# A change to a kernel

A Trainium2 kernel in raw Bass. Each change is traced through the code before it is run; then its result is given, and at the end why.

## The inputs

From the reference program:

~~~python
kernel_name = 'mk_audio_tower_d1_tok_audfeat1024_r4_b59509'
~~~

The reference program's inputs, by name, type and shape:

~~~text
x: float32 [64, 1, 750]
L0_tok_w1: float32 [32, 1, 15]
L0_tok_b1: float32 [32]
L0_tok_w2: float32 [64, 32, 7]
L0_tok_b2: float32 [64]
L0_tok_w3: float32 [256, 64, 9]
L0_tok_b3: float32 [256]
L0_tok_w4: float32 [256, 8, 3]
L0_tok_b4: float32 [256]
L0_tok_w5: float32 [256, 256, 1]
L0_tok_b5: float32 [256]
L0_tok_rope_freqs: float32 [8]
L0_tok_norm_w: float32 [256]
L0_attn_w_qkv: float32 [256, 3072]
L0_attn_w_out: float32 [1024, 256]
L0_attn_b_out: float32 [256]
L0_attn_ln_gamma: float32 [256]
L0_attn_ln_beta: float32 [256]
L0_ffn_Wg: float32 [256, 8]
L0_ffn_W1: float32 [8, 256, 512]
L0_ffn_W2: float32 [8, 512, 256]
~~~

## The kernel

This version passes the check below. Parts that the changes do not touch are left out, as marked.

~~~python
from contextlib import ExitStack
import concourse.bass as bass
from concourse import mybir
F32 = mybir.dt.float32
F32R = mybir.dt.float32r
BF16 = mybir.dt.bfloat16
ALU = mybir.AluOpType
ACT = mybir.ActivationFunctionType
AX = mybir.AxisListType
P = 128
CLIPS = 64
FRAMES = 5
DIM = 256
KC = DIM // P
HEADS, HEAD_DIM = 32, 32
INNER = HEADS * HEAD_DIM
HC = INNER // P
EXPERTS, HIDDEN = 8, 512
HK = HIDDEN // P
Q4 = 4
GROUP_CLIPS = 6
GT = GROUP_CLIPS * FRAMES
GROUPS = -(-CLIPS // GROUP_CLIPS)
STACKS = -(-GROUPS // Q4)
SLOTS = STACKS * P
TOK = GROUPS * GT
FULL_GROUPS = CLIPS // GROUP_CLIPS
REST_CLIPS = CLIPS - FULL_GROUPS * GROUP_CLIPS
C1, K1, S1, PAD1 = 32, 15, 8, 7
PER = 4
WINDOW = S1 * (PER - 1) + K1
WINDOW_ROWS = 64
L1 = 94
BLOCKS = 24
C2, K2, PAD2 = 64, 7, 3
L2 = 24
C3, K3, S3, PAD3 = 256, 9, 5, 4
PAIRS = (K3 + 1) // 2
H2_COLS = PAD3 + L2 + 1
BANK = 512
C1_STEP = BANK // CLIPS
C_PARTS = BLOCKS // C1_STEP
PAIR_COUNT = HC // 2
UNITS = STACKS * PAIR_COUNT
DEPTH = 3
SCOLS = 2 * GT
PROJ_BANK = 4
SHARED_PV = 3
OUT_BANK = (7, 3, 0)
TURN_BANK = (7, 7, 7)
UP_BANK = (1, 2, 3, 0)
WARM = (5, 3, 20, 4, 0, 0)
POOL_STORES = (1, 3, 5)
RAW_SLOTS, SPLIT_SLOTS = 4, 3
ECOLS = KC * HIDDEN + HK * DIM
PIECES = 4
PIECE = ECOLS // PIECES
SCALE = float(HEAD_DIM) ** -0.5
PI = 3.14159265358979
TWO_PI_HI, TWO_PI_MID, TWO_PI_LO = 6.28125, 1.9353071693331003e-03, 1.025271e-11
ROUNDER = 12582912.0
LN_EPS, RMS_EPS, ATT_EPS, TOP_EPS = 1e-5, 1e-8, 1e-6, 1e-8
COL_B1, COL_B2, COL_B3, COL_B4, COL_FRAME, COL_FREQ, COL_PHASE, COL_SIGN, SMALL = 0, 1, 2, 4, 6, 7, 39, 71, 103
ROW_NORM, ROW_BOUT, ROW_GAMMA, ROW_BETA, ROW_B5, ROWS = range(6)
def unit_of(u):
    s, p = divmod(u, PAIR_COUNT)
    return s, p, min(Q4, GROUPS - Q4 * s)
def pv_bank(u):
    return 0 if u < SHARED_PV or u == UNITS - 2 else PROJ_BANK
def build(nc, xw, small, w2, w3, w45, rows, consts, w_qkv, w_out, W1, W2, out):
    with ExitStack() as ctx:
        def sb(name, shape, dt=F32, life=ctx):
            return life.enter_context(nc.sbuf_tensor(name, shape, dt))
        def sem(name):
            return ctx.enter_context(nc.semaphore(name))
        with ExitStack() as conv:
            xw_s = sb("xw_s", [WINDOW_ROWS, P + BLOCKS * CLIPS], life=conv)
            w2_s = sb("w2_s", [P, 2, C2], life=conv)
            w3_s = sb("w3_s", [P, PAIRS, C3], life=conv)
            w45_s = sb("w45_s", [P, KC * 3 * P + KC * DIM], life=conv)
            h1 = sb("h1", [P, (BLOCKS + 1) * CLIPS], life=conv)
            h2 = sb("h2", [P, H2_COLS, CLIPS], life=conv)
            h3 = sb("h3", [P, KC, FRAMES + 2, CLIPS], life=conv)
            h4 = sb("h4", [P, KC, SLOTS], life=conv)
        raw = sb("raw", [P, RAW_SLOTS, ECOLS])
        w4_s = w45_s[:, 0:KC * 3 * P].rearrange("p (m j o) -> p m j o", m=KC, j=3)
        w5_s = w45_s[:, KC * 3 * P:].rearrange("p (k o) -> p k o", k=KC)
        sb("conv_rest", [P, 1280])
        with ExitStack() as early:
            qkv_raw = sb("qkv_raw", [P, KC, 3 * INNER], life=early)
        att_hi = sb("att_hi", [P, HC, SLOTS], F32R)
        att_lo = sb("att_lo", [P, HC, SLOTS], F32R)
        with ExitStack() as early:
            qkv_hi = sb("qkv_hi", [P, KC, 3 * INNER], F32R, life=early)
            qkv_lo = sb("qkv_lo", [P, KC, 3 * INNER], F32R, life=early)
        exp_hi = sb("exp_hi", [P, SPLIT_SLOTS, ECOLS], F32R)
        exp_lo = sb("exp_lo", [P, SPLIT_SLOTS, ECOLS], F32R)
        with ExitStack() as early:
            qT = sb("qT", [P, HC, TOK], life=early)
            kT = sb("kT", [P, HC, TOK], life=early)
            v_s = sb("v_s", [P, STACKS, INNER], life=early)
        hid_hi = sb("hid_hi", [P, 2 * HK, SLOTS], F32R)
        hid_lo = sb("hid_lo", [P, 2 * HK, SLOTS], F32R)
# ... lines 104 to 107 left out
        wout_lo = sb("wout_lo", [P, HC, DIM], F32R)
        small_s = sb("small_s", [P, SMALL])
        ones_s = sb("ones_s", [1, P])
        rows_s = sb("rows_s", [P, ROWS, DIM])
# ... lines 112 to 139 left out
        gate_lo = sb("gate_lo", [P, KC, EXPERTS], F32R)
        zeros = sb("zeros", [P, BANK], BF16)
        logit = sb("logit", [P, STACKS, EXPERTS])
        gmax = sb("gmax", [P, STACKS])
        gsum = sb("gsum", [P, STACKS])
        gprob = sb("gprob", [P, STACKS, 16])
        gtop = sb("gtop", [P, STACKS, 8])
        gfind = sb("gfind", [P, STACKS, 8])
        gleft = sb("gleft", [P, STACKS, 16])
        comb = sb("comb", [P, STACKS, EXPERTS])
        ps = ctx.enter_context(nc.psum_tensor("ps", [P, 8, BANK], F32))
        ld_x = [sem(f"ld_x{c}") for c in range(C_PARTS)]
        ld_small, ld_w2, ld_w3, ld_w45 = sem("ld_small"), sem("ld_w2"), sem("ld_w3"), sem("ld_w45")
        ld_rows, ld_consts = sem("ld_rows"), sem("ld_consts")
        ld_qkv = [sem(f"ld_qkv{i}") for i in range(6)]
        ld_raw = [sem(f"ld_raw{i}") for i in range(RAW_SLOTS)]
        pad_zero, end_zero = sem("pad_zero"), sem("end_zero")
        const_ready, prob_zero = sem("const_ready"), sem("prob_zero")
        conv1_mm, conv1_act = sem("conv1_mm"), sem("conv1_act")
        conv2_mm, conv2_act, conv2_up = sem("conv2_mm"), sem("conv2_act"), sem("conv2_up")
        conv3_mm, conv3_act = sem("conv3_mm"), sem("conv3_act")
        conv4_mm, conv4_act = sem("conv4_mm"), sem("conv4_act")
        conv5_mm, conv5_act = sem("conv5_mm"), sem("conv5_act")
        angle, sines, table_ready = sem("angle"), sem("sines"), sem("table_ready")
        gate_split, zeros_ready = sem("gate_split"), sem("zeros_ready")
        rope_part, rope_y = sem("rope_part"), sem("rope_y")
        squares, rstd_var = sem("squares"), sem("rstd_var")
        root = [sem(f"root{i}") for i in range(4)]
        stat_ready = [None] + [sem(f"stat_ready{i}") for i in range(1, 4)]
        mv_ready = [None] + [sem(f"mv_ready{i}") for i in range(1, 4)]
        h_ready = sem("h_ready")
        xn_ready, xT_mm, xT_high, xT_low = sem("xn_ready"), sem("xT_mm"), sem("xT_high"), sem("xT_low")
        raw_low_pool = sem("raw_low_pool")
        qkv_high, qkv_low, qkv_low_pool = sem("qkv_high"), sem("qkv_low"), sem("qkv_low_pool")
        proj_mm, proj_out = sem("proj_mm"), sem("proj_out")
# ... lines 175 to 184 left out
        def v(s, *halves):
            return ("project", [("v", s, half) for half in halves])
        def qk(p, first=0, end=4):
            return ("project", [(kind, hc) for hc in (2 * p, 2 * p + 1) for kind in "qk"][first:end])
        plan = [v(0, 0), ("turn 1", 1), v(0, 1), ("turn 1", 2), qk(0),
                ("scores", 0), qk(1),
# ... lines 191 to 203 left out
        items = [it for what, some in plan if what == "project" for it in some]
        item_at = {it: i for i, it in enumerate(items)}
        def done_before(kind, step):
            return sum(what == kind for what, _ in plan[:plan.index(step)])
        piece_order = [4, 5, 0, 2, 1, 3]
        DVE_LOW = 4
        def piece_of(it):
            if it[0] == "v":
                return 4 + it[2]
            return (0 if it[0] == "q" else 2) + it[1] // 4
        split_after = {u: [] for u in range(UNITS)}
        for n in range(PIECES * (1 + SPLIT_SLOTS)):
            split_after[n if n < PIECES else PIECES + 1 + (n - PIECES) // 2].append(divmod(n, PIECES))
        def for_pool(j, piece):
            return 1 <= j <= SPLIT_SLOTS and piece % 2 == 1
        def low_count(j, pieces, of_pool):
            order = [divmod(n, PIECES) for n in range(PIECES * j + pieces)]
            return sum(for_pool(*it) == of_pool for it in order)
        def steps_of(u):
            at = plan.index(("scores", u))
            end = plan.index(("scores", u + 1)) if u + 1 < UNITS else len(plan)
            return plan[at + 1:end]
        def moving(x, kc, first=0, end=GROUPS):
            return x[:, kc, :].rearrange("p (g t) -> p g t", t=32)[:, first:end, 0:GT]
        def down_at(e, s):
            if e == EXPERTS - 1:
                return ps[:, (6, 7, 0)[s], 0:DIM]
            return ps[:, 4 + 2 * (e % 2) + s // 2, DIM * (s % 2):DIM * (s % 2) + DIM]
        def pads(x):
            g = x.rearrange("p n (g t) -> p n g t", t=32)
            return g[:, :, 0:GROUPS, GT:], g[:, :, GROUPS, :]
        def product(pe, dst, pairs, start=True):
            for i, ((w_hi, w_lo), (x_hi, x_lo)) in enumerate(pairs):
                pe.matmul(dst, w_hi, x_hi, start=(start and i == 0), stop=False)
                pe.matmul(dst, w_hi, x_lo, start=False, stop=False)
                last = pe.matmul(dst, w_lo, x_hi, start=False, stop=(i == len(pairs) - 1))
            return last
        def att_copy(dst, u):
            s, p, quads = unit_of(u)
            base = pv_bank(u)
            d = dst[:, 2 * p:2 * p + 2, P * s:P * (s + 1)].rearrange("p c (q i) -> p q c i", q=Q4)
            a = ps[:, base:base + Q4, 0:SCOLS].rearrange("p q (c t) -> p q c t", t=GT)
            return d[:, 0:quads, :, 0:GT], a[:, 0:quads]
# ... lines 247 to 249 left out
        def _(sp):
            for c in range(C_PARTS):
                a = slice(P + BANK * c if c else 0, P + BANK * (c + 1))
                sp.dma_start(xw_s[:, a], xw[:, a]).then_inc(ld_x[c], 16)
                if c == 0:
                    sp.dma_start(small_s[:], small).then_inc(ld_small, 16)
            sp.dma_start(w2_s[:], w2).then_inc(ld_w2, 16)
            sp.dma_start(w3_s[:], w3).then_inc(ld_w3, 16)
            qkv_v = w_qkv.rearrange("(k p) n -> p k n", p=P)
            def load_qkv(some):
                for i in some:
                    a = slice(BANK * i, BANK * (i + 1))
                    sp.dma_start(qkv_raw[:, :, a], qkv_v[:, :, a]).then_inc(ld_qkv[i], 16)
            load_qkv(piece_order[0:2])
            sp.dma_start(w45_s[:], w45).then_inc(ld_w45, 16)
            sp.dma_start(rows_s[:].rearrange("p a b -> p (a b)"), rows.broadcast_to([P, ROWS * DIM])).then_inc(ld_rows, 16)
            load_qkv(piece_order[2:6])
            sp.dma_start(consts_s[:], consts).then_inc(ld_consts, 16)
            sp.wait_ge(conv5_mm, STACKS)
            for j in range(EXPERTS + 1):
                slot = j % RAW_SLOTS
                if j >= RAW_SLOTS:
                    sp.wait_ge(raw_high, PIECES * (j - RAW_SLOTS + 1))
                    sp.wait_ge(raw_low, low_count(j - RAW_SLOTS, PIECES, False))
                    if j > RAW_SLOTS:
                        sp.wait_ge(raw_low_pool, low_count(j - RAW_SLOTS, PIECES, True))
                if j == 0:
                    sp.dma_start(raw[:, slot, :].rearrange("p (k d) -> p k d", k=HC),
                                 w_out.rearrange("(k p) d -> p k d", p=P)).then_inc(ld_raw[slot], 32)
                    continue
                e = j - 1
                sp.dma_start(raw[:, slot, 0:KC * HIDDEN].rearrange("p (k n) -> p k n", k=KC),
                             W1[e].rearrange("(k p) n -> p k n", p=P)).then_inc(ld_raw[slot], 16)
                sp.dma_start(raw[:, slot, KC * HIDDEN:].rearrange("p (k n) -> p k n", k=HK),
                             W2[e].rearrange("(k p) n -> p k n", p=P)).then_inc(ld_raw[slot], 16)
            for g in range(GROUPS):
                s, q = divmod(g, Q4)
                if g in POOL_STORES:
                    continue
                sp.wait_ge(mixed, STACKS * (EXPERTS - 1) + s + 1)
                n = min(GT, CLIPS * FRAMES - GT * g)
                sp.dma_start(out_rows[GT * g:GT * g + n, :], h[32 * q:32 * q + n, s, :]).then_inc(stored, 16)
            by_pool = len(POOL_STORES)
            sp.wait_ge(stored, 16 * (GROUPS - by_pool))
            sp.wait_ge(stored_pool, 16 * by_pool)
        @block.tensor
        def _(pe):
            def keep_warm(n, bank, columns=BANK):
                for _ in range(n):
                    pe.matmul(ps[:, bank, 0:columns], zeros[:, 0:P], zeros[:, 0:columns], start=True, stop=True)
            pe.wait_ge(zeros_ready, 1)
            keep_warm(WARM[0], 7)
            for c in range(C_PARTS):
                pe.wait_ge(ld_x[c], 16)
                pe.matmul(ps[:, c, :], xw_s[:, 0:P], xw_s[:, P + BANK * c:P + BANK * (c + 1)], start=True, stop=True)\
                  .then_inc(conv1_mm, 1)
            pe.wait_ge(ld_w2, 16)
            pe.wait_ge(pad_zero, 1)
            pe.wait_ge(end_zero, 1)
            for c in range(C_PARTS):
                pe.wait_ge(conv1_act, c + 1)
                for b in range(2):
                    at = (C1_STEP * c + b) * CLIPS
                    mm = pe.matmul(ps[0:C2, 3 + c, :], w2_s[:, b, :], h1[:, at:at + BANK], start=(b == 0), stop=(b == 1))
                mm.then_inc(conv2_mm, 1)
            keep_warm(WARM[1], 7)
            pe.wait_ge(ld_w3, 16)
            pe.wait_ge(pad_zero, 3)
            pe.wait_ge(conv2_act, C_PARTS)
            pe.wait_ge(conv2_up, C_PARTS)
            for m in range(KC):
                for j in range(PAIRS):
                    k = P if 2 * j + 1 < K3 else C2
                    x = h2[0:k, 2 * j:2 * j + S3 * (FRAMES - 1) + 1:S3, :]
                    mm = pe.matmul(ps[:, 6 + m, 0:FRAMES * CLIPS], w3_s[0:k, j, P * m:P * (m + 1)], x,
                                   start=(j == 0), stop=(j == PAIRS - 1))
                mm.then_inc(conv3_mm, 1)
            pe.wait_ge(ld_w45, 16)
            for m in range(KC):
                pe.wait_ge(conv3_act, m + 1)
                for j in range(3):
                    mm = pe.matmul(ps[:, m, 0:FRAMES * CLIPS], w4_s[:, m, j, :], h3[:, m, j:j + FRAMES, :],
                                   start=(j == 0), stop=(j == 2))
                mm.then_inc(conv4_mm, 1)
            pe.wait_ge(const_ready, 1)
            pe.wait_ge(ld_rows, 16)
            for s in range(STACKS):
                pe.matmul(ps[:, 2 + s, 0:DIM], ones_s[:], rows_s[0:1, ROW_B5, :], start=True, stop=False)
            pe.wait_ge(conv4_act, KC)
            for s in range(STACKS):
                for k in range(KC):
                    mm = pe.matmul(ps[:, 2 + s, 0:DIM], h4[:, k, P * s:P * (s + 1)], w5_s[:, k, :],
                                   start=False, stop=(k == KC - 1))
                mm.then_inc(conv5_mm, 1)
            def turn(n, s, bank):
                pe.wait_ge(xn_ready, STACKS * n + s + 1)
                for k in range(KC):
                    mm = pe.transpose(ps[:, bank, P * k:P * (k + 1)], xn[:, s, P * k:P * (k + 1)], ident_s)
                mm.then_inc(xT_mm, 1)
            def split_ready(n):
                pe.wait_ge(xT_high, n)
                pe.wait_ge(xT_low, n)
            def project(some):
                for it in some:
                    i = item_at[it]
                    piece = piece_order.index(piece_of(it)) + 1
                    pe.wait_ge(qkv_high, piece)
                    if piece <= DVE_LOW:
                        pe.wait_ge(qkv_low, piece)
                    else:
                        pe.wait_ge(qkv_low_pool, piece - DVE_LOW)
                    if i >= 4:
                        pe.wait_ge(proj_out, i - 3)
                    bank = PROJ_BANK + i % 4
                    if it[0] == "v":
                        _, s, half = it
                        at = 2 * INNER + half * BANK
                        mm = product(pe, ps[:, bank, :],
                                     [((xT_hi[:, k, P * s:P * (s + 1)], xT_lo[:, k, P * s:P * (s + 1)]),
                                       (qkv_hi[:, k, at:at + BANK], qkv_lo[:, k, at:at + BANK])) for k in range(KC)])
                    else:
                        at = (0 if it[0] == "q" else INNER) + it[1] * P
                        mm = product(pe, ps[:, bank, 0:TOK],
                                     [((qkv_hi[:, k, at:at + P], qkv_lo[:, k, at:at + P]),
                                       (moving(xT_hi, k), moving(xT_lo, k))) for k in range(KC)])
                    mm.then_inc(proj_mm, 1)
            def scores(u):
                s, p, quads = unit_of(u)
# ... lines 378 to 388 left out
                for hcl in range(2):
                    for q in range(quads):
                        g = Q4 * s + q
                        for b in range(Q4):
                            rows_ = slice(32 * b, 32 * b + 32)
                            mm = pe.matmul(ps[32 * q:32 * q + GT, b, GT * hcl:GT * (hcl + 1)],
                                           qT[rows_, 2 * p + hcl, GT * g:GT * (g + 1)],
                                           kT[rows_, 2 * p + hcl, GT * g:GT * (g + 1)],
                                           start=False, stop=True, skip_group_check=True)
                mm.then_inc(score_mm, 1)
            def pv(u):
                s, p, quads = unit_of(u)
# ... lines 401 to 411 left out
                else:
                    pe.wait_ge(att_high, u if u < UNITS - 2 else u - 1)
                    pe.wait_ge(att_low, u if u < UNITS - 2 else u - 1)
                base = pv_bank(u)
                for hcl in range(2):
                    for b in range(Q4):
                        head = 4 * (2 * p + hcl) + b
                        for q in range(quads):
                            mm = pe.matmul(ps[32 * b:32 * b + 32, base + q, GT * hcl:GT * (hcl + 1)],
                                           v_s[32 * q:32 * q + GT, s, 32 * head:32 * head + 32],
                                           probT[32 * q:32 * q + GT, u % DEPTH, 2 * b + hcl, 0:GT],
                                           start=True, stop=True)
                mm.then_inc(pv_mm, 1)
            def out_project(s):
                pe.wait_ge(att_high, PAIR_COUNT * (s + 1))
# ... lines 427 to 446 left out
            for what, arg in plan:
# ... lines 448 to 469 left out
                elif what == "warm":
                    pe.wait_ge(out_read, outs)
                    keep_warm(arg, 7)
            def up(e, first=0, end=GROUPS):
                pe.wait_ge(raw_high, PIECES * (e + 1) + PIECES // 2)
                pe.wait_ge(raw_low, low_count(e + 1, PIECES // 2, False))
# ... lines 476 to 478 left out
                for m in range(HK):
# ... lines 480 to 485 left out
                    for k in range(KC):
                        at = k * HIDDEN + P * m
                        x = [t[:, k, 32 * first:] if last else moving(t, k, first, end) for t in (xT_hi, xT_lo)]
                        pairs.append(((exp_hi[:, slot, at:at + P], exp_lo[:, slot, at:at + P]), x))
                    mm = product(pe, ps[:, UP_BANK[n % 4], GT * first:GT * first + P if last else GT * end], pairs)
                    if end == GROUPS:
                        mm.then_inc(up_mm, 1)
            def gate(s):
                a = slice(P * s, P * (s + 1))
                product(pe, ps[:, 6, EXPERTS * s:EXPERTS * (s + 1)],
                        [((xT_hi[:, k, a], xT_lo[:, k, a]), (gate_hi[:, k, :], gate_lo[:, k, :]))
                         for k in range(KC)]).then_inc(gate_mm, 1)
            def down(e):
# ... lines 499 to 506 left out
                for s in range(STACKS):
                    pairs = []
                    for k in range(HK):
                        at = KC * HIDDEN + k * DIM
                        n = HK * (e % 2) + k
                        pairs.append(((hid_hi[:, n, P * s:P * (s + 1)], hid_lo[:, n, P * s:P * (s + 1)]),
                                      (exp_hi[:, slot, at:at + DIM], exp_lo[:, slot, at:at + DIM])))
                    product(pe, down_at(e, s), pairs).then_inc(down_mm, 1)
            split_ready(STACKS + 2)
# ... lines 516 to 530 left out
                down(e)
        @block.scalar
        def _(act):
            b1 = small_s[:, COL_B1:COL_B1 + 1]
            act.wait_ge(ld_small, 16)
            for c in range(C_PARTS):
                act.wait_ge(conv1_mm, c + 1)
                at, n = (C1_STEP * c + 1) * CLIPS, BANK
                if c == C_PARTS - 1:
                    n = BANK - CLIPS
                    act.activation(h1[0:64, at + n:at + BANK], ps[0:64, c, n:BANK], ACT.Gelu, bias=b1[0:64, :])
                act.activation(h1[:, at:at + n], ps[:, c, 0:n], ACT.Gelu, bias=b1).then_inc(conv1_act, 1)
            act.wait_ge(pad_zero, 2)
            for c in range(C_PARTS):
                act.wait_ge(conv2_mm, c + 1)
                at = PAD3 + C1_STEP * c
                act.activation(h2[0:C2, at:at + C1_STEP, :].rearrange("p a b -> p (a b)"), ps[0:C2, 3 + c, :], ACT.Gelu,
                               bias=small_s[0:C2, COL_B2:COL_B2 + 1]).then_inc(conv2_act, 1)
            act.wait_ge(angle, 8)
            act.activation(table[:], ang[:, 5, :], ACT.Sin).then_inc(sines, 1)
            for m in range(KC):
                act.wait_ge(conv3_mm, m + 1)
                act.activation(h3[:, m, 1:1 + FRAMES, :].rearrange("p a b -> p (a b)"), ps[:, 6 + m, 0:FRAMES * CLIPS],
                               ACT.Gelu, bias=small_s[:, COL_B3 + m:COL_B3 + m + 1]).then_inc(conv3_act, 1)
            act.wait_ge(pad_zero, 4)
            for m in range(KC):
                act.wait_ge(conv4_mm, m + 1)
                bias = small_s[:, COL_B4 + m:COL_B4 + m + 1]
                src = ps[:, m, 0:FRAMES * CLIPS].rearrange("p (t b) -> p b t", t=FRAMES)
                dst = h4[:, m, :].rearrange("p (g i) -> p g i", i=32)
                full = FULL_GROUPS * GROUP_CLIPS
                act.activation(dst[:, 0:FULL_GROUPS, 0:GT].rearrange("p g (b t) -> p g b t", t=FRAMES),
                               src[:, 0:full, :].rearrange("p (g b) t -> p g b t", b=GROUP_CLIPS), ACT.Gelu, bias=bias)
                act.activation(dst[:, FULL_GROUPS, 0:REST_CLIPS * FRAMES].rearrange("p (b t) -> p b t", t=FRAMES),
                               src[:, full:CLIPS, :], ACT.Gelu, bias=bias).then_inc(conv4_act, 1)
            for s in range(STACKS):
                act.wait_ge(conv5_mm, s + 1)
                act.activation(x5[:, s, :], ps[:, 2 + s, 0:DIM], ACT.Gelu).then_inc(conv5_act, 1)
            for s in range(STACKS):
                act.wait_ge(rope_y, s + 1)
                act.activation(xn[:, s, :], ropa[:, s, :], ACT.Square, accum_out=ssq[:, s:s + 1]).then_inc(squares, 1)
            def turned(n, s, bank):
                act.wait_ge(xT_mm, STACKS * n + s + 1)
                src = ps[:, bank, 0:KC * P].rearrange("p (k i) -> p k i", k=KC)
                act.activation(xT_hi[:, :, P * s:P * (s + 1)], src, ACT.Copy).then_inc(xT_high, 1)
            def copy_out(some):
                for it in some:
                    i = item_at[it]
                    act.wait_ge(proj_mm, i + 1)
                    bank = PROJ_BANK + i % 4
                    if it[0] == "v":
                        dst, src = v_s[:, it[1], BANK * it[2]:BANK * (it[2] + 1)], ps[:, bank, :]
                    else:
                        dst, src = (qT if it[0] == "q" else kT)[:, it[1], :], ps[:, bank, 0:TOK]
                    act.activation(dst, src, ACT.Copy).then_inc(proj_out, 1)
            def exponentials(u):
                act.wait_ge(s_shift, u + 1)
                e = prob[:, u % DEPTH, :, 0:GT]
                act.activation(e, e, ACT.Exp, scale=SCALE).then_inc(s_exp, 1)
            def attended(u):
                act.wait_ge(pv_mm, u + 1)
                if u == 0:
                    act.wait_ge(att_zero, 1)
                dst, src = att_copy(att_hi, u)
                act.activation(dst, src, ACT.Copy).then_inc(att_high, 1)
            def split(j, piece):
                act.wait_ge(ld_raw[j % RAW_SLOTS], 32 * (j // RAW_SLOTS + 1))
                if j >= 1:
                    if j <= SPLIT_SLOTS:
                        act.wait_ge(proj_mm, len(items))
                    else:
                        act.wait_ge(down_mm, STACKS * (j - SPLIT_SLOTS))
                a = slice(PIECE * piece, PIECE * (piece + 1))
                dst = wout_hi[:].rearrange("p k d -> p (k d)") if j == 0 else exp_hi[:, (j - 1) % SPLIT_SLOTS, :]
                act.activation(dst[:, a], raw[:, j % RAW_SLOTS, a], ACT.Copy).then_inc(raw_high, 1)
            def follow(steps):
                for what, arg in steps:
                    if what == "project":
                        copy_out(arg)
                    elif what == "turn 1":
                        turned(0, arg, arg)
                    elif what == "pv":
                        attended(arg)
                    elif what == "turn 2":
                        turned(1, arg, TURN_BANK[arg])
# ... lines 616 to 623 left out
            for e in range(EXPERTS):
                for m in range(HK):
                    n = HK * e + m
                    act.wait_ge(up_mm, n + 1)
                    if n >= 2:
                        act.wait_ge(sq_done, n - 1)
                        act.wait_ge(hid_high, n - 1)
                    ahead = TOK if e else 2 * Q4 * GT
                    if e == 0:
                        act.activation(relu[:, n % 2, ahead:].rearrange("p (g t) -> p g t", t=GT),
# ... lines 634 to 638 left out
                        act.wait_ge(down_mm, STACKS * (e - 1))
                    if n == 0:
                        act.wait_ge(pad_zero, 5)
                    dst = hid_hi[:, n % (2 * HK), :].rearrange("p (g t) -> p g t", t=32)[:, 0:GROUPS, 0:GT]
                    act.activation(dst, relu[:, n % 2, :].rearrange("p (g t) -> p g t", t=GT), ACT.Square)\
                       .then_inc(hid_high, 1)
                if e == 0:
                    act.wait_ge(g_step, 3)
                    act.activation(logit[:], logit[:], ACT.Exp).then_inc(g_exp, 1)
                if e >= 1 and e + 3 <= EXPERTS:
                    for piece in range(PIECES):
                        split(e + 3, piece)
        @block.gpsimd
        def _(pool):
            pool.memset(h1[:, 0:CLIPS], 0.0).then_inc(pad_zero, 1)
            pool.memset(h2[:, 0:PAD3, :], 0.0)
            pool.memset(h2[:, PAD3 + L2 - 1:, :], 0.0).then_inc(pad_zero, 1)
            pool.memset(h3[:, :, 0:FRAMES + 2:FRAMES + 1, :], 0.0).then_inc(pad_zero, 1)
            pool.memset(h4[:], 0.0).then_inc(pad_zero, 1)
            pool.memset(ones_s[:], 1.0).then_inc(const_ready, 1)
            pool.memset(power[:], -0.5)
            pool.memset(gprob[:], -1.0)
            pool.memset(gfind[:], -1.0)
            pool.memset(prob[:], 0.0).then_inc(prob_zero, 1)
            for n, i in list(enumerate(piece_order))[DVE_LOW:]:
                a = slice(BANK * i, BANK * (i + 1))
                pool.wait_ge(qkv_high, n + 1)
                pool.tensor_tensor(qkv_lo[:, :, a], qkv_raw[:, :, a], qkv_hi[:, :, a].bitcast(F32), ALU.subtract)\
                    .then_inc(qkv_low_pool, 1)
            n_root = [0]
            def inverse_root(kind, s, src, scale, eps):
                pool.tensor_scalar(var[:, kind, s:s + 1], src, scale, eps, ALU.mult, ALU.add).then_inc(rstd_var, 1)
                n_root[0] += 1
                pool.wait_ge(rstd_var, n_root[0])
                pool.tensor_tensor(rstd[:, kind, s:s + 1], var[:, kind, s:s + 1], power[:, 0:1], ALU.pow)\
                    .then_inc(root[kind], 1)
            def rms_root(s):
                pool.wait_ge(squares, s + 1)
                inverse_root(0, s, ssq[:, s:s + 1], 1.0 / DIM, RMS_EPS)
            def ln_root(kind, s):
                pool.wait_ge(mv_ready[kind], s + 1)
                inverse_root(kind, s, mv[:, kind - 1, s, 1:2], 1.0, ATT_EPS if kind == 2 else LN_EPS)
            rms_root(0)
            rms_root(1)
# ... lines 683 to 688 left out
            pool.tensor_copy(maskk_s[:], maskk_f).then_inc(const_ready, 1)
            pool.wait_ge(qkv_low, DVE_LOW)
            pool.wait_ge(qkv_low_pool, len(piece_order) - DVE_LOW)
            for x in (att_hi, att_lo):
                for pad in pads(x[:].bitcast(F32)):
# ... lines 694 to 697 left out
            def normed(u):
                pool.wait_ge(s_inv, u + 1)
                e = prob[:, u % DEPTH, :, 0:GT]
                pool.tensor_tensor(e, e, ssum[:, u % DEPTH, :, None].broadcast_to([P, Q4 * 2, GT]), ALU.mult)\
                    .then_inc(s_norm, 1)
            def split(j, piece):
                a = slice(PIECE * piece, PIECE * (piece + 1))
                slot = (j - 1) % SPLIT_SLOTS
                pool.wait_ge(raw_high, PIECES * j + piece + 1)
                pool.tensor_tensor(exp_lo[:, slot, a], raw[:, j % RAW_SLOTS, a], exp_hi[:, slot, a].bitcast(F32),
                                   ALU.subtract).then_inc(raw_low_pool, 1)
            for u in range(UNITS):
# ... lines 710 to 714 left out
                for what, arg in steps_of(u):
# ... lines 716 to 721 left out
                    elif what == "clear":
                        pool.wait_ge(pv_mm, UNITS)
                        for x in (hid_hi, hid_lo):
                            for pad in pads(x[:].bitcast(F32)):
                                ms = pool.memset(pad, 0.0)
                        ms.then_inc(pad_zero, 1)
            ln_root(2, 2)
            ln_root(3, 2)
# ... lines 730 to 734 left out
            for g in range(GROUPS):
                s, q = divmod(g, Q4)
                if g in POOL_STORES:
                    pool.wait_ge(mixed, STACKS * (EXPERTS - 1) + s + 1)
                    n = min(GT, CLIPS * FRAMES - GT * g)
                    pool.dma_start(out_rows[GT * g:GT * g + n, :], h[32 * q:32 * q + n, s, :]).then_inc(stored_pool, 16)
        @block.vector
        def _(dve):
            dve.memset(zeros[:], 0.0).then_inc(zeros_ready, 1)
            dve.memset(h1[64:P, BLOCKS * CLIPS:], 0.0).then_inc(end_zero, 1)
            dve.wait_ge(ld_small, 16)
            phase = small_s[:, COL_PHASE:COL_PHASE + 32]
            n_angle = [0]
            def angle_step(ins):
                n_angle[0] += 1
                ins.then_inc(angle, 1)
                dve.wait_ge(angle, n_angle[0])
            angle_step(dve.tensor_scalar(ang[:, 0, :], small_s[:, COL_FREQ:COL_FREQ + 32], small_s[:, COL_FRAME:COL_FRAME + 1], None, ALU.mult))
            angle_step(dve.tensor_tensor(ang[:, 1, :], ang[:, 0, :], phase, ALU.add))
            angle_step(dve.tensor_scalar(ang[:, 2, :], ang[:, 1, :], 1.0 / (2 * PI), ROUNDER, ALU.mult, ALU.add))
            angle_step(dve.tensor_scalar(ang[:, 2, :], ang[:, 2, :], ROUNDER, None, ALU.subtract))
            angle_step(dve.scalar_tensor_tensor(out=ang[:, 3, :], in0=ang[:, 2, :], scalar=-TWO_PI_HI, in1=ang[:, 0, :],
                                                op0=ALU.mult, op1=ALU.add))
            angle_step(dve.scalar_tensor_tensor(out=ang[:, 4, :], in0=ang[:, 2, :], scalar=-TWO_PI_MID, in1=ang[:, 3, :],
                                                op0=ALU.mult, op1=ALU.add))
            angle_step(dve.tensor_tensor(ang[:, 3, :], ang[:, 4, :], phase, ALU.add))
            angle_step(dve.tensor_scalar(ang[:, 5, :], ang[:, 3, :], 3.1415925, -3.1415925, ALU.min, ALU.max))
            def round_qkv(n):
                a = slice(BANK * piece_order[n], BANK * (piece_order[n] + 1))
                dve.wait_ge(ld_qkv[piece_order[n]], 16)
                dve.tensor_copy(qkv_hi[:, :, a], qkv_raw[:, :, a]).then_inc(qkv_high, 1)
            def rest_qkv(n):
                a = slice(BANK * piece_order[n], BANK * (piece_order[n] + 1))
                dve.wait_ge(qkv_high, n + 1)
                dve.tensor_tensor(qkv_lo[:, :, a], qkv_raw[:, :, a], qkv_hi[:, :, a].bitcast(F32), ALU.subtract)\
                   .then_inc(qkv_low, 1)
            def up_half(c):
                dve.wait_ge(conv2_act, c + 1)
                at = PAD3 + C1_STEP * c
                dve.tensor_copy(h2[C2:P, at - 1:at - 1 + C1_STEP, :], h2[0:C2, at:at + C1_STEP, :]).then_inc(conv2_up, 1)
            dve.wait_ge(pad_zero, 2)
            round_qkv(0)
            up_half(0)
            rest_qkv(0)
            up_half(1)
            round_qkv(1)
            up_half(2)
            rest_qkv(1)
            for n in (2, 3):
                round_qkv(n)
                rest_qkv(n)
            dve.wait_ge(sines, 1)
            dve.tensor_tensor(table[:], table[:], small_s[:, COL_SIGN:COL_SIGN + 32], ALU.mult).then_inc(table_ready, 1)
            for n in (4, 5):
                round_qkv(n)
            cos_b, sin_b = (table[:, None, i:i + 16].broadcast_to([P, 16, 16]) for i in (0, 16))
            dve.wait_ge(table_ready, 1)
            def rope_products(s):
                dve.wait_ge(conv5_act, s + 1)
                x, a, b = (t[:, s, :].rearrange("p (h d) -> p h d", d=16) for t in (x5, ropa, ropb))
                dve.tensor_tensor(a, x, cos_b, ALU.mult).then_inc(rope_part, 1)
                for i in range(2):
                    dve.tensor_tensor(b[:, :, i::2], x[:, :, 1 - i::2], sin_b[:, :, i::2], ALU.mult).then_inc(rope_part, 1)
            def rope_sum(s):
                dve.wait_ge(rope_part, 3 * (s + 1))
                dve.tensor_tensor(ropa[:, s, :], ropa[:, s, :], ropb[:, s, :], ALU.add).then_inc(rope_y, 1)
            def rms(s):
                dve.wait_ge(rope_y, s + 1)
                dve.wait_ge(root[0], s + 1)
                dve.scalar_tensor_tensor(out=h[:, s, :], in0=ropa[:, s, :], scalar=rstd[:, 0, s:s + 1],
                                         in1=rows_s[:, ROW_NORM, :], op0=ALU.mult, op1=ALU.mult).then_inc(h_ready, 1)
            def moments(kind, s, src, ready, count):
                dve.wait_ge(ready, count)
                dve.bn_stats(stats[:, s, :], src[:, s, :]).then_inc(stat_ready[kind], 1)
                dve.wait_ge(stat_ready[kind], s + 1)
                dve.bn_aggr(mv[:, kind - 1, s, :], stats[:, s, :]).then_inc(mv_ready[kind], 1)
            def normalize(kind, s):
                dve.wait_ge(root[kind], s + 1)
                dve.wait_ge(mv_ready[kind], s + 1)
                dve.tensor_scalar(xn[:, s, :], h[:, s, :], mv[:, kind - 1, s, 0:1], rstd[:, kind, s:s + 1],
                                  ALU.subtract, ALU.mult).then_inc(xn_ready, 1)
            def turned(n, s, bank):
                dve.wait_ge(xT_high, STACKS * n + s + 1)
                a = slice(P * s, P * (s + 1))
                src = ps[:, bank, 0:KC * P].rearrange("p (k i) -> p k i", k=KC)
                dve.tensor_tensor(xT_lo[:, :, a], src, xT_hi[:, :, a].bitcast(F32), ALU.subtract).then_inc(xT_low, 1)
# ... lines 821 to 841 left out
            def top(u):
                dve.wait_ge(score_mm, u + 1)
                src = ps[:, 0:Q4, 0:SCOLS].rearrange("p b (c t) -> p b c t", t=GT)
                dve.tensor_reduce(smax[:, u % DEPTH].rearrange("p (b c) -> p b c", b=Q4), src, AX.X, ALU.max).then_inc(s_max, 1)
            def shift(u):
                dve.wait_ge(s_max, u + 1)
                if u == 0:
                    dve.wait_ge(prob_zero, 1)
                if u >= DEPTH:
                    dve.wait_ge(s_turn, u - DEPTH + 1)
                src = ps[:, 0:Q4, 0:SCOLS].rearrange("p b (c t) -> p b c t", t=GT)
                m = smax[:, u % DEPTH].rearrange("p (b c) -> p b c", b=Q4)
                dst = prob[:, u % DEPTH].rearrange("p (b c) t -> p b c t", b=Q4)[:, :, :, 0:GT]
                dve.tensor_tensor(dst, src, m[:, :, :, None].broadcast_to([P, Q4, 2, GT]), ALU.subtract).then_inc(s_shift, 1)
            def sums(u):
                dve.wait_ge(s_exp, u + 1)
                dve.tensor_reduce(ssum[:, u % DEPTH], prob[:, u % DEPTH, :, 0:GT], AX.X, ALU.add).then_inc(s_sum, 1)
            def inverse(u):
                dve.wait_ge(s_sum, u + 1)
                dve.reciprocal(ssum[:, u % DEPTH], ssum[:, u % DEPTH]).then_inc(s_inv, 1)
            def turn_probs(u):
                dve.wait_ge(s_norm, u + 1)
                if u >= DEPTH:
                    dve.wait_ge(pv_mm, u - DEPTH + 1)
                dve.transpose(probT[:, u % DEPTH].rearrange("p c t -> p (c t)"),
                              prob[:, u % DEPTH].rearrange("p c t -> p (c t)")).then_inc(s_turn, 1)
            def attended(u):
                dve.wait_ge(att_high, u + 1)
                (dst, src), (hi, _) = att_copy(att_lo, u), att_copy(att_hi, u)
                dve.tensor_tensor(dst, src, hi.bitcast(F32), ALU.subtract).then_inc(att_low, 1)
            def split(j, piece):
                dve.wait_ge(raw_high, PIECES * j + piece + 1)
                a = slice(PIECE * piece, PIECE * (piece + 1))
                if j == 0:
                    dst, hi = wout_lo[:].rearrange("p k d -> p (k d)"), wout_hi[:].rearrange("p k d -> p (k d)")
                else:
                    dst, hi = exp_lo[:, (j - 1) % SPLIT_SLOTS, :], exp_hi[:, (j - 1) % SPLIT_SLOTS, :]
                dve.tensor_tensor(dst[:, a], raw[:, j % RAW_SLOTS, a], hi[:, a].bitcast(F32), ALU.subtract)\
                   .then_inc(raw_low, 1)
            def centred(s):
                out_s = ps[:, OUT_BANK[s], 0:DIM]
                dve.wait_ge(out_mm, s + 1)
                dve.bn_stats(stats[:, s, :], out_s).then_inc(stat_ready[2], 1)
                dve.wait_ge(stat_ready[2], s + 1)
                dve.bn_aggr(mv[:, 1, s, :], stats[:, s, :]).then_inc(mv_ready[2], 1)
                dve.wait_ge(mv_ready[2], s + 1)
                dve.scalar_tensor_tensor(out=ropa[:, s, :], in0=out_s, scalar=mv[:, 1, s, 0:1],
                                         in1=rows_s[:, ROW_GAMMA, :], op0=ALU.subtract, op1=ALU.mult).then_inc(out_read, 1)
            def residual(s):
                dve.wait_ge(out_read, s + 1)
                dve.wait_ge(root[2], s + 1)
                dve.wait_ge(hb_ready, s + 1)
                dve.scalar_tensor_tensor(out=h[:, s, :], in0=ropa[:, s, :], scalar=rstd[:, 2, s:s + 1],
                                         in1=hb[:, s, :], op0=ALU.mult, op1=ALU.add).then_inc(h_ready, 1)
                moments(3, s, h, h_ready, STACKS + s + 1)
# ... lines 897 to 927 left out
                def step(ins):
                    n_gate[0] += 1
                    ins.then_inc(g_step, 1)
                    dve.wait_ge(g_step, n_gate[0])
                def wide(x):
                    return x[:, :, None].broadcast_to([P, STACKS, EXPERTS])
# ... lines 934 to 953 left out
            def low_parts(e):
                for m in range(HK):
                    n = HK * e + m
                    dve.wait_ge(sq_done, n + 1)
                    dve.wait_ge(hid_high, n + 1)
                    if n == 0:
                        dve.wait_ge(pad_zero, 5)
                    hi, lo = (x[:, n % (2 * HK), :].rearrange("p (g t) -> p g t", t=32)[:, 0:GROUPS, 0:GT]
                              for x in (hid_hi, hid_lo))
                    dve.tensor_tensor(lo, sq[:, n % 2, :].rearrange("p (g t) -> p g t", t=GT), hi.bitcast(F32),
                                      ALU.subtract).then_inc(hid_low, 1)
            def mix(e):
                for s in range(STACKS):
                    dve.wait_ge(down_mm, STACKS * e + (s if e == EXPERTS - 1 else max(s, 1)) + 1)
                    if e:
                        dve.wait_ge(mixed, STACKS * (e - 1) + s + 1)
                    dve.scalar_tensor_tensor(out=h[:, s, :], in0=down_at(e, s), scalar=comb[:, s, e:e + 1], in1=h[:, s, :],
                                             op0=ALU.mult, op1=ALU.add).then_inc(mixed, 1)
# ... lines 972 to 981 left out
_OUT = ((CLIPS, FRAMES, DIM), "float32")
def kernel(**inputs):
    import numpy as np
    import concourse.bacc as bacc
    from concourse.bass_utils import run_bass_kernel_spmd
    a = {k: np.ascontiguousarray(v) for k, v in inputs.items()}
    f = np.float32
    arrays = {}
    x = a["x"][:, 0, :]
    padded = np.zeros((CLIPS, PER * S1 * (BLOCKS - 1) + WINDOW + PAD1), f)
    padded[:, PAD1:PAD1 + x.shape[1]] = x
    windows = np.stack([padded[:, PER * S1 * w:PER * S1 * w + WINDOW].T for w in range(BLOCKS)], 1)
    w = np.zeros((WINDOW, PER, C1), f)
    for i in range(PER):
        w[S1 * i:S1 * i + K1, i, :] = a["L0_tok_w1"][:, 0, :].T
    arrays["xw"] = np.zeros((WINDOW_ROWS, P + BLOCKS * CLIPS), f)
    arrays["xw"][:WINDOW] = np.concatenate([w.reshape(WINDOW, P), windows.reshape(WINDOW, BLOCKS * CLIPS)], 1)
    slot = np.arange(P)
    small = np.zeros((P, SMALL), f)
    small[:, COL_FRAME] = slot % 32 % FRAMES
    small[:, COL_PHASE:COL_PHASE + 16] = PI / 2
    small[:, COL_SIGN:COL_SIGN + 32] = np.concatenate([np.ones(16, f), np.tile(np.array([-1.0, 1.0], f), 8)])
    mask_q, mask_k = np.zeros((P, P), f), np.zeros((P, SCOLS), f)
    for b in range(Q4):
        for c in range(GROUP_CLIPS):
            mask_q[32 * b + c] = (slot % 32 < GT) & (slot % 32 // FRAMES == c)
            mask_k[32 * b + c] = np.where(np.arange(SCOLS) % GT // FRAMES == c, 0.0, -2.0 ** 100)
    small[:, COL_B1] = np.tile(a["L0_tok_b1"], PER)
    small[:C2, COL_B2] = a["L0_tok_b2"]
    small[:, COL_B3:COL_B3 + 2] = a["L0_tok_b3"].reshape(KC, P).T
    small[:, COL_B4:COL_B4 + 2] = a["L0_tok_b4"].reshape(KC, P).T
    small[:, COL_FREQ:COL_FREQ + 32] = np.tile(np.repeat(a["L0_tok_rope_freqs"], 2), 2)
    arrays["small"] = small
    w = np.zeros((2, PER, C1, C2), f)
    for j in range(K2):
        at = PER - PAD2 + j
        w[at // PER, at % PER] = a["L0_tok_w2"][:, :, j].T
    arrays["w2"] = w.reshape(2, P, C2).transpose(1, 0, 2)
    w = np.zeros((2 * PAIRS, C2, C3), f)
    w[:K3] = a["L0_tok_w3"].transpose(2, 1, 0)
    arrays["w3"] = w.reshape(PAIRS, P, C3).transpose(1, 0, 2)
    w = np.zeros((P, KC, 3, P), f)
    per_group = a["L0_tok_w4"].shape[1]
    for o in range(DIM):
        first = o % P // per_group * per_group
        w[first:first + per_group, o // P, :, o % P] = a["L0_tok_w4"][o]
    w5 = a["L0_tok_w5"][:, :, 0].T.reshape(KC, P, DIM).transpose(1, 0, 2)
    arrays["w45"] = np.concatenate([w.reshape(P, -1), w5.reshape(P, -1)], 1)
    arrays["rows"] = np.concatenate([a[k] for k in ("L0_tok_norm_w", "L0_attn_b_out", "L0_attn_ln_gamma",
                                                    "L0_attn_ln_beta", "L0_tok_b5")]).reshape(1, ROWS * DIM)
    gate = a["L0_ffn_Wg"].reshape(KC, P, EXPERTS).transpose(1, 0, 2).reshape(P, -1)
    arrays["consts"] = np.concatenate([np.eye(P, dtype=f), mask_q, mask_k, gate], 1)
    arrays["w_qkv"] = a["L0_attn_w_qkv"]
    arrays["w_out"] = a["L0_attn_w_out"]
    arrays["W1"] = a["L0_ffn_W1"]
    arrays["W2"] = a["L0_ffn_W2"]
    nc = bacc.Bacc("TRN2", target_bir_lowering=False, num_devices=1)
    sent, args = {}, []
    for name, value in arrays.items():
        sent[f"in_{name}"] = np.ascontiguousarray(value)
        args.append(nc.dram_tensor(f"in_{name}", value.shape, mybir.dt.from_np(value.dtype), kind="ExternalInput").ap())
    out = nc.dram_tensor("out_tokens", _OUT[0], mybir.dt.from_np(np.dtype(_OUT[1])), kind="ExternalOutput").ap()
# ... lines 1044 to 1046 left out
~~~

## The check

Each version is built for the chip and then run in the instruction-level simulator with its race detector on. The run must end, and the outputs must be finite and agree with the reference within bounds. A version can fail by a data race, a semaphore race, a deadlock, NaN or inf, wrong values, a read of memory that it has not written, or a refusal by the build. The simulator fills memory that was never written with NaN and refuses most reads of bytes that still belong to an earlier tile. The race detector takes semaphore waits and drains, with what follows from them, as order. Queue order serves between TensorE's matmuls and transposes, except in the row-tile case below; on another engine it does not order a compute instruction's write after an earlier compute instruction's read, whatever the distance. It also counts as data races, when nothing orders them, two engines on one PSUM bank and 32-partition quadrant, reads included; two matmuls from different row tiles of one tiling mode into one bank and quadrant; and two Pool instructions in which different Q7 cores both read or both write the same 16 partitions, the cores being counted from each operand's start partition. A wait on an engine's compute instruction covers its earlier compute instructions. Most reads of SBUF or PSUM bytes last written under another tensor's name are refused, padding included.

## Change 1, to the kernel above

~~~diff
--- before.py
+++ after.py
@@ -29,14 +29,14 @@
 C1, K1, S1, PAD1 = 32, 15, 8, 7
 PER = 4
 WINDOW = S1 * (PER - 1) + K1
-WINDOW_ROWS = 64
 L1 = 94
 BLOCKS = 24
 C2, K2, PAD2 = 64, 7, 3
 L2 = 24
 C3, K3, S3, PAD3 = 256, 9, 5, 4
 PAIRS = (K3 + 1) // 2
-H2_COLS = PAD3 + L2 + 1
+H2_COLS = (PAD3 + L2) // 2 + 1
+PARITIES = 2
 BANK = 512
 C1_STEP = BANK // CLIPS
 C_PARTS = BLOCKS // C1_STEP
@@ -74,9 +74,9 @@
         def sem(name):
             return ctx.enter_context(nc.semaphore(name))
         with ExitStack() as conv:
-            xw_s = sb("xw_s", [WINDOW_ROWS, P + BLOCKS * CLIPS], life=conv)
-            w2_s = sb("w2_s", [P, 2, C2], life=conv)
-            w3_s = sb("w3_s", [P, PAIRS, C3], life=conv)
+            xw_s = sb("xw_s", [WINDOW, P + BLOCKS * CLIPS], life=conv)
+            w2_s = sb("w2_s", [P, 3, P], life=conv)
+            w3_s = sb("w3_s", [P, PARITIES, PAIRS, C3], life=conv)
             w45_s = sb("w45_s", [P, KC * 3 * P + KC * DIM], life=conv)
             h1 = sb("h1", [P, (BLOCKS + 1) * CLIPS], life=conv)
             h2 = sb("h2", [P, H2_COLS, CLIPS], life=conv)
@@ -85,7 +85,7 @@
         raw = sb("raw", [P, RAW_SLOTS, ECOLS])
         w4_s = w45_s[:, 0:KC * 3 * P].rearrange("p (m j o) -> p m j o", m=KC, j=3)
         w5_s = w45_s[:, KC * 3 * P:].rearrange("p (k o) -> p k o", k=KC)
-        sb("conv_rest", [P, 1280])
+        sb("conv_rest", [P, 1920])
         with ExitStack() as early:
             qkv_raw = sb("qkv_raw", [P, KC, 3 * INNER], life=early)
         att_hi = sb("att_hi", [P, HC, SLOTS], F32R)
@@ -156,7 +156,7 @@
         pad_zero, end_zero = sem("pad_zero"), sem("end_zero")
         const_ready, prob_zero = sem("const_ready"), sem("prob_zero")
         conv1_mm, conv1_act = sem("conv1_mm"), sem("conv1_act")
-        conv2_mm, conv2_act, conv2_up = sem("conv2_mm"), sem("conv2_act"), sem("conv2_up")
+        conv2_mm, conv2_act = sem("conv2_mm"), sem("conv2_act")
         conv3_mm, conv3_act = sem("conv3_mm"), sem("conv3_act")
         conv4_mm, conv4_act = sem("conv4_mm"), sem("conv4_act")
         conv5_mm, conv5_act = sem("conv5_mm"), sem("conv5_act")
@@ -306,23 +306,28 @@
             pe.wait_ge(ld_w2, 16)
             pe.wait_ge(pad_zero, 1)
             pe.wait_ge(end_zero, 1)
+            h1_blocks = h1[:].rearrange("p (w b) -> p w b", b=CLIPS)
             for c in range(C_PARTS):
                 pe.wait_ge(conv1_act, c + 1)
-                for b in range(2):
-                    at = (C1_STEP * c + b) * CLIPS
-                    mm = pe.matmul(ps[0:C2, 3 + c, :], w2_s[:, b, :], h1[:, at:at + BANK], start=(b == 0), stop=(b == 1))
+                for b in range(3):
+                    at = C1_STEP * c + b
+                    mm = pe.matmul(ps[:, 3 + c, 0:BANK // 2], w2_s[:, b, :], h1_blocks[:, at:at + C1_STEP - 1:2, :],
+                                   start=(b == 0), stop=(b == 2))
                 mm.then_inc(conv2_mm, 1)
             keep_warm(WARM[1], 7)
             pe.wait_ge(ld_w3, 16)
             pe.wait_ge(pad_zero, 3)
             pe.wait_ge(conv2_act, C_PARTS)
-            pe.wait_ge(conv2_up, C_PARTS)
             for m in range(KC):
-                for j in range(PAIRS):
-                    k = P if 2 * j + 1 < K3 else C2
-                    x = h2[0:k, 2 * j:2 * j + S3 * (FRAMES - 1) + 1:S3, :]
-                    mm = pe.matmul(ps[:, 6 + m, 0:FRAMES * CLIPS], w3_s[0:k, j, P * m:P * (m + 1)], x,
-                                   start=(j == 0), stop=(j == PAIRS - 1))
+                dst = ps[:, 6 + m, 0:FRAMES * CLIPS].rearrange("p (t b) -> p t b", b=CLIPS)
+                for odd in range(PARITIES):
+                    for n, j in enumerate((1, 2, 3, 4, 0) if odd else range(PAIRS)):
+                        rows_ = slice(0, C2) if (odd, j) == (0, PAIRS - 1) else slice(C2, P) if (odd, j) == (1, 0) else slice(0, P)
+                        first = S3 * odd // 2 + j
+                        frames = FRAMES // 2 + 1 - odd
+                        mm = pe.matmul(dst[:, odd::2, :], w3_s[rows_, odd, j, P * m:P * (m + 1)],
+                                       h2[rows_, first:first + S3 * (frames - 1) + 1:S3, :],
+                                       start=(n == 0), stop=(n == PAIRS - 1))
                 mm.then_inc(conv3_mm, 1)
             pe.wait_ge(ld_w45, 16)
             for m in range(KC):
@@ -543,9 +548,9 @@
             act.wait_ge(pad_zero, 2)
             for c in range(C_PARTS):
                 act.wait_ge(conv2_mm, c + 1)
-                at = PAD3 + C1_STEP * c
-                act.activation(h2[0:C2, at:at + C1_STEP, :].rearrange("p a b -> p (a b)"), ps[0:C2, 3 + c, :], ACT.Gelu,
-                               bias=small_s[0:C2, COL_B2:COL_B2 + 1]).then_inc(conv2_act, 1)
+                at = (PAD3 + C1_STEP * c) // 2
+                act.activation(h2[:, at:at + C1_STEP // 2, :].rearrange("p a b -> p (a b)"), ps[:, 3 + c, 0:BANK // 2],
+                               ACT.Gelu, bias=small_s[:, COL_B2:COL_B2 + 1]).then_inc(conv2_act, 1)
             act.wait_ge(angle, 8)
             act.activation(table[:], ang[:, 5, :], ACT.Sin).then_inc(sines, 1)
             for m in range(KC):
@@ -651,8 +656,8 @@
         @block.gpsimd
         def _(pool):
             pool.memset(h1[:, 0:CLIPS], 0.0).then_inc(pad_zero, 1)
-            pool.memset(h2[:, 0:PAD3, :], 0.0)
-            pool.memset(h2[:, PAD3 + L2 - 1:, :], 0.0).then_inc(pad_zero, 1)
+            pool.memset(h2[:, 0:PAD3 // 2, :], 0.0)
+            pool.memset(h2[:, H2_COLS - 1:, :], 0.0).then_inc(pad_zero, 1)
             pool.memset(h3[:, :, 0:FRAMES + 2:FRAMES + 1, :], 0.0).then_inc(pad_zero, 1)
             pool.memset(h4[:], 0.0).then_inc(pad_zero, 1)
             pool.memset(ones_s[:], 1.0).then_inc(const_ready, 1)
@@ -768,19 +773,7 @@
                 dve.wait_ge(qkv_high, n + 1)
                 dve.tensor_tensor(qkv_lo[:, :, a], qkv_raw[:, :, a], qkv_hi[:, :, a].bitcast(F32), ALU.subtract)\
                    .then_inc(qkv_low, 1)
-            def up_half(c):
-                dve.wait_ge(conv2_act, c + 1)
-                at = PAD3 + C1_STEP * c
-                dve.tensor_copy(h2[C2:P, at - 1:at - 1 + C1_STEP, :], h2[0:C2, at:at + C1_STEP, :]).then_inc(conv2_up, 1)
-            dve.wait_ge(pad_zero, 2)
-            round_qkv(0)
-            up_half(0)
-            rest_qkv(0)
-            up_half(1)
-            round_qkv(1)
-            up_half(2)
-            rest_qkv(1)
-            for n in (2, 3):
+            for n in range(DVE_LOW):
                 round_qkv(n)
                 rest_qkv(n)
             dve.wait_ge(sines, 1)
@@ -994,8 +987,7 @@
     w = np.zeros((WINDOW, PER, C1), f)
     for i in range(PER):
         w[S1 * i:S1 * i + K1, i, :] = a["L0_tok_w1"][:, 0, :].T
-    arrays["xw"] = np.zeros((WINDOW_ROWS, P + BLOCKS * CLIPS), f)
-    arrays["xw"][:WINDOW] = np.concatenate([w.reshape(WINDOW, P), windows.reshape(WINDOW, BLOCKS * CLIPS)], 1)
+    arrays["xw"] = np.concatenate([w.reshape(WINDOW, P), windows.reshape(WINDOW, BLOCKS * CLIPS)], 1)
     slot = np.arange(P)
     small = np.zeros((P, SMALL), f)
     small[:, COL_FRAME] = slot % 32 % FRAMES
@@ -1007,19 +999,21 @@
             mask_q[32 * b + c] = (slot % 32 < GT) & (slot % 32 // FRAMES == c)
             mask_k[32 * b + c] = np.where(np.arange(SCOLS) % GT // FRAMES == c, 0.0, -2.0 ** 100)
     small[:, COL_B1] = np.tile(a["L0_tok_b1"], PER)
-    small[:C2, COL_B2] = a["L0_tok_b2"]
+    small[:, COL_B2] = np.tile(a["L0_tok_b2"], 2)
     small[:, COL_B3:COL_B3 + 2] = a["L0_tok_b3"].reshape(KC, P).T
     small[:, COL_B4:COL_B4 + 2] = a["L0_tok_b4"].reshape(KC, P).T
     small[:, COL_FREQ:COL_FREQ + 32] = np.tile(np.repeat(a["L0_tok_rope_freqs"], 2), 2)
     arrays["small"] = small
-    w = np.zeros((2, PER, C1, C2), f)
-    for j in range(K2):
-        at = PER - PAD2 + j
-        w[at // PER, at % PER] = a["L0_tok_w2"][:, :, j].T
-    arrays["w2"] = w.reshape(2, P, C2).transpose(1, 0, 2)
-    w = np.zeros((2 * PAIRS, C2, C3), f)
-    w[:K3] = a["L0_tok_w3"].transpose(2, 1, 0)
-    arrays["w3"] = w.reshape(PAIRS, P, C3).transpose(1, 0, 2)
+    w = np.zeros((3, PER, C1, 2, C2), f)
+    for second in range(2):
+        for j in range(K2):
+            at = PER * (1 + second) - PAD2 + j
+            w[at // PER, at % PER, :, second] = a["L0_tok_w2"][:, :, j].T
+    arrays["w2"] = w.reshape(3, P, P).transpose(1, 0, 2)
+    w = np.zeros((PARITIES, 2 * PAIRS, C2, C3), f)
+    for odd in range(PARITIES):
+        w[odd, odd:odd + K3] = a["L0_tok_w3"].transpose(2, 1, 0)
+    arrays["w3"] = w.reshape(PARITIES, PAIRS, P, C3).transpose(2, 0, 1, 3)
     w = np.zeros((P, KC, 3, P), f)
     per_group = a["L0_tok_w4"].shape[1]
     for o in range(DIM):
~~~

### Trace

1. Hunks in order.
- Constants: WINDOW_ROWS goes; H2_COLS = (4+24)//2+1 = 15, was 29; PARITIES = 2.
- Shapes: xw_s [39, 1664], w2_s [128,3,128], w3_s [128,2,5,256], h2 [128,15,64]; conv_rest 1280 to 1920.
- Semaphore conv2_up is removed.
- PE conv2: three matmuls per c into ps[:, 3+c, 0:256], reading strided h1 blocks; the conv2_up wait goes.
- PE conv3: two parity groups into strided views of bank 6+m, with K slices 0:64, 64:128 or 0:128.
- ACT conv2: 128 partitions, 4 columns of h2 per c.
- Pool: h2 memsets on columns 0:2 and 14.
- DVE: up_half and the pad_zero wait go.
- Host: xw unpadded, b2 tiled twice, w2 and w3 relaid.

2. SBUF placement. The conv tensors, in floats per partition, were 1664+128+1280+1280+1600+1856+896+768 = 9472. They are now 1664+384+2560+1280+1600+960+896+768 = 10112. raw is 4×2048 = 8192 and is allocated after the conv scope closes, so conv_rest has to cover the overhang: 8192+1280 = 9472 before, 8192+1920 = 10112 now. Both sums match, so qkv_raw starts clear of h4. Growth is 640×4 = 2560 bytes. Lines 104 to 139 hold allocations that are left out, so the total cannot be formed. The raw loads still follow `sp.wait_ge(conv5_mm, STACKS)`.

3. conv1 with K = 39. `xw_s[:, 0:P]` and the moving slice both span 39 partitions from partition 0, and the DMA fills all 39. A 39-row DMA runs on k = 13 engines and its semaphore still means landed at 16. The 39 rows lie inside the same 64-row strip as before. Nothing unwritten is read.

4. conv2 reads of h1. ACT part c writes blocks 8c+1..8c+8; Pool zeroes block 0. PE reads `h1_blocks[:, at:at + 7:2, :]` with at = 8c+b. For c=0: b=0 gives 0,2,4,6; b=1 gives 1,3,5,7; b=2 gives 2,4,6,8. The highest block is 8c+8, covered by `conv1_act >= c+1`. For c=2, b=2 the blocks are 18..24; block 24 is written on partitions 0:64 by the earlier ACT instruction, which the increment on the later one covers, and on 64:128 by the end_zero memset, which PE awaits. The moving size is 4×64 = 256, equal to `BANK // 2`.

5. conv2 arithmetic. For second=0, at = 1..7 falls in blocks 0 and 1; for second=1, at = 5..11 falls in blocks 1 and 2. Column i of part c thus gives output position 8c+2i on partitions 0:64 and 8c+2i+1 on 64:128. The bias is tiled to match.

6. h2 layout and padding. ACT writes columns at = (4+8c)//2 = 2, 6, 10, four each, so 2..13. Column k holds padded position 2k below and 2k+1 above. Pool zeroes columns 0, 1 and 14, padded positions 0..3 and 28, 29. The old memset began at 27, but ACT overwrote column 27 with output 23 after `pad_zero >= 2`, so real data at 27 is unchanged in meaning. All 15 columns are written on all partitions, and PE waits on `pad_zero >= 3` and `conv2_act >= 3`.

7. conv3 indices. Frame t needs padded positions 5t..5t+8. For odd=0, first = j and frames = 3: columns j, j+5, j+10, at most 14; frame 2i starts at 10i, column 5i. For odd=1, first = 2+j and frames = 2: columns 2+j, 7+j, at most 11; column 2 holds positions 4 and 5, and the shifted weights put tap 0 in the upper half of pair 0, as frame 1 needs. Sizes 192 and 128 match `dst[:, 0::2]` and `dst[:, 1::2]`.

8. Written bits of bank 6+m. Does the second `start=True` spoil the first group? The Trainium skill, "PSUM — Partial Sum Buffer", says a first matmul clears bits, not data, over the bank. The even group has ended with n=4 before the odd group starts, and its columns are not written again. The odd group overwrites its own columns with j=1 and accumulates the rest. The even frames keep their sums.

9. Row tiles inside one bank. The sequence for each m is: even j=0..3 with K=128, even j=4 on rows `slice(0, C2)`, odd j=1..4 with K=128, odd j=0 on rows `slice(C2, P)`. The two K=64 matmuls both have 128 output columns, so they share one tiling mode, one at row tile 0 and one at row tile 64. Both write ps[:, 6+m], all four quadrants. Is anything ordering them? The loop has no wait between them; the only semaphore is `mm.then_inc(conv3_mm, 1)` after the last, and no PE wait or drain stands inside the m loop. Four full-array matmuls lie between them, but that is queue order only, and the check takes queue order between TensorE instructions except across row tiles. It counts two matmuls from different row tiles of one mode into one bank and quadrant as a race. The Trainium skill, "PSUM — Partial Sum Buffer", states that different row tiles may not use one bank at once and that software must synchronise them; guarding goes by bank and quadrant, so the disjoint even and odd columns do not help. The passing version had only the row-0 half tile in these banks. This pair is unordered by any wait, first in bank 6 at m=0.

10. Other writers of bank 7. `keep_warm(WARM[1], 7)` writes with the full array before m=1; these are same-queue matmuls in the full mode and no other engine reads bank 7 until `conv3_mm >= 2`.

11. Waits lost with up_half. DVE loses `pad_zero >= 2` and `conv2_act >= 1..3`. Its remaining steps round_qkv and rest_qkv touch qkv_raw, qkv_hi and qkv_lo, guarded by ld_qkv and qkv_high; these lie outside the conv region per step 2. Counts stay at qkv_high 6 and qkv_low 4 = DVE_LOW. The following `dve.wait_ge(sines, 1)` waits on an ACT instruction after the conv2 activations, so both lost orders are regained before the later DVE work. PE no longer waits on conv2_up, and nothing increments it.

12. Weighing. Layout, counts, indices and values hold in steps 2 to 8 and 10 to 11. One fault stands: the row-0 and row-64 half-tile matmuls of step 9 into bank 6, present on every schedule. The doubt is whether the detector accepts the intervening full-array matmuls as a chain of queue order; the rule as stated names only waits and drains across row tiles. A build refusal over the extra 2560 bytes cannot be judged from the printed lines. The forecast is a data race on PSUM in conv3.

Verdict before the run: it fails with a data race (chance of passing: 36 in 100).

### Result

The version failed with a data race.

~~~text
PsumBankConflict: PSUM bank conflict (core 0): PE WRITE(ps) and the earlier PE WRITE(ps) both use PSUM bank 6, partitions 0-31, and nothing orders them: the earlier instruction is PE instruction #25 and engine PE is only synchronized with PE instructions through #17. PSUM collision: two Tensor Engine matmuls from different row tiles (stationary operands at SBUF partitions 0 and 64, tiling mode 64x128) write the same PSUM bank quadrant (partitions 0-127 and 0-127) without ordering. The PE array runs different row tiles of one tiling mode concurrently; on trn2 this is NRT error 1004 (PSUM_COLLISION) at 4 or more fp32 columns per matmul and silently wrong sums at 1-2 columns.
Prior Instruction I-156 :  PE Matmult out=[dt.float32@ps_set+3072:[[4096, 128], [128, 3], [1, 64]]] in=[dt.float32@h2_set+256:[[960, 64], [320, 3], [1, 64]], dt.float32@w3_s_set+1024:[[2560, 64], [1, 128]]] start_tensor_calc=False stop_tensor_calc=True tile_size=(64, 128) tile_position=(0, 0) 
Current Instruction I-161 :  PE Matmult out=[dt.float32@ps_set+3136:[[4096, 128], [128, 2], [1, 64]]] in=[dt.float32@h2_set+61568:[[960, 64], [320, 2], [1, 64]], dt.float32@w3_s_set+165120:[[2560, 64], [1, 128]]] start_tensor_calc=False stop_tensor_calc=True tile_size=(64, 128) tile_position=(64, 0)  update:S[conv3_mm]++1
~~~

## Trying a fix

Step 9 found it: #25 (I-156) is the even group's j=4 at partition 0, I-161 the odd group's j=0 at partition 64, both mode 64x128 in bank 6. A repair must keep them off different row tiles; full-height operands do, since w3 already holds zeros there.

~~~diff
--- before.py
+++ after.py
@@ -323,9 +323,8 @@
                 for odd in range(PARITIES):
                     for n, j in enumerate((1, 2, 3, 4, 0) if odd else range(PAIRS)):
-                        rows_ = slice(0, C2) if (odd, j) == (0, PAIRS - 1) else slice(C2, P) if (odd, j) == (1, 0) else slice(0, P)
                         first = S3 * odd // 2 + j
                         frames = FRAMES // 2 + 1 - odd
-                        mm = pe.matmul(dst[:, odd::2, :], w3_s[rows_, odd, j, P * m:P * (m + 1)],
-                                       h2[rows_, first:first + S3 * (frames - 1) + 1:S3, :],
+                        mm = pe.matmul(dst[:, odd::2, :], w3_s[:, odd, j, P * m:P * (m + 1)],
+                                       h2[:, first:first + S3 * (frames - 1) + 1:S3, :],
                                        start=(n == 0), stop=(n == PAIRS - 1))
                 mm.then_inc(conv3_mm, 1)
~~~

All conv3 matmuls now use the full array, so no row-tile pair remains in banks 6 and 7. The added products use weight rows 9 (even) and 0 (odd), which np.zeros leaves at zero and the DMA loads. Their h2 columns, 14 included, are written on all partitions, so no NaN enters. The remaining risk is a hidden later fault; it looks small. Chance of passing: 90 in 100.

The patched version passed the check.

The pass confirms that conv3 with full-height operands has no unordered row tiles in banks 6 and 7, and that the zero weights meet finite data; it was not run on a chip. It cures the fault and gives up only the two half-height slices. The cause's "must keep them off different row tiles" is too strong: a semaphore wait between the two matmuls would also order them.

## Why change 1 failed

The check takes queue order between TensorE instructions except across row tiles, and the Trainium skill, "PSUM — Partial Sum Buffer", agrees: different row tiles may not use one bank at once, and software must order them. Before the change, conv3 had only the row-0 half tile (`k = C2`) in these banks. Error 1004 was measured on trn2 for such writes; whether these two would overlap on a chip, with four full-array matmuls between them, was not run.

The trace in hindsight. Step 9 decided it, and the run bears it out. Step 10's "no other engine reads bank 7 until `conv3_mm >= 2`" also holds on a recount. The result settles both doubts of step 12: intervening full-array matmuls do not count as order across row tiles, and the extra 2560 bytes were built. Step 2 left the space total open because the allocations were left out. The patched version's pass agrees with steps 4 to 8.

To carry over. When a change slices the contraction rows of matmuls so that they use different row tiles of one tiling mode, as with half-height tiles at partitions 0 and 64, check whether they write one PSUM bank and 32-partition quadrant with no semaphore wait or drain between them; disjoint columns and other matmuls in between do not count as order in the check.
